# A change to a kernel

A Trainium2 kernel in raw Bass. Each change is traced through the code before it is run; then its result is given, and at the end why.

## The inputs

From the reference program:

~~~python
kernel_name = 'mk_gnn_ffn_d1_gnn_r8_426f53'
_drawn_inputs = setup_inputs
def setup_inputs(seed: int=0):
    np.random.seed(seed)
    _w = jnp.asarray
    def _rec_inputs():
        import jax
        import jax.numpy as jnp
        _gk = jax.random.key(seed)
        x = -0.0003713 + 1 * jax.random.normal(jax.random.fold_in(_gk, 1), (6250, 256), jnp.float32)
        _s = jax.random.randint(jax.random.fold_in(_gk, 2), (50000,), 0, 6250, jnp.int32)
        _d = jax.random.randint(jax.random.fold_in(_gk, 3), (50000,), 0, 6250, jnp.int32)
        _loop = jnp.arange(6250, dtype=jnp.int32)
        src = jnp.concatenate([_s, _d, _loop])
        dst = jnp.concatenate([_d, _s, _loop])
        _o = jnp.argsort(dst, stable=True)
        src = src[_o]
        dst = dst[_o]
        edge_weight = 0.00107675 + 0.999702 * jax.random.normal(jax.random.fold_in(_gk, 12), (106250,), jnp.float32)
        return (x, src, dst, edge_weight)
    x, src, dst, edge_weight = _rec_inputs()
    def _L0_gnn_setup():
        import jax, jax.numpy as jnp
        import numpy as np
        N = 6250
        NNZ = 100000
        D = 256
        key = jax.random.key(seed)
        k1, k2, k3, k4 = jax.random.split(key, 4)
        m = jax.random.normal(k1, (N, D), dtype=jnp.float32)
        row = jnp.sort(jax.random.randint(k2, (NNZ,), 0, N))
        col = jax.random.randint(k3, (NNZ,), 0, N)
        vals = jax.random.normal(k4, (NNZ,), dtype=jnp.float32)
        return {'m': m, 'row': row, 'col': col, 'vals': vals}
    _L0_gnn_all = _L0_gnn_setup()
    _L0_gnn_in = {k: v for k, v in _L0_gnn_all.items() if k in ()}
    del _L0_gnn_all
    def _L0_ffn_setup():
        import jax, jax.numpy as jnp
        import numpy as np
        TOP_K = 2
        key = jax.random.key(seed)
        ks = jax.random.split(key, 4)
        B, L, D, H, E = (8, 512, 256, 1024, 8)
        s = 0.02
        return {'x': jax.random.normal(ks[0], (B, L, D), jnp.float32), 'Wg': jax.random.normal(ks[1], (D, E), jnp.float32) * s, 'bg': jnp.zeros((E,), jnp.float32), 'W1': jax.random.normal(ks[2], (E, D, H), jnp.float32) * s, 'b1': jnp.zeros((E, H), jnp.float32), 'W2': jax.random.normal(ks[3], (E, H, D), jnp.float32) * s, 'b2': jnp.zeros((E, D), jnp.float32)}
    _L0_ffn_all = _L0_ffn_setup()
    _L0_ffn_in = {k: v for k, v in _L0_ffn_all.items() if k in ('Wg', 'bg', 'W1', 'b1', 'W2', 'b2')}
    del _L0_ffn_all
    return {'x': x, 'src': src, 'dst': dst, 'edge_weight': edge_weight, 'L0_ffn_Wg': _L0_ffn_in['Wg'], 'L0_ffn_bg': _L0_ffn_in['bg'], 'L0_ffn_W1': _L0_ffn_in['W1'], 'L0_ffn_b1': _L0_ffn_in['b1'], 'L0_ffn_W2': _L0_ffn_in['W2'], 'L0_ffn_b2': _L0_ffn_in['b2']}
def setup_inputs(seed=0):
    import zlib
    import numpy as np
    out = dict(_drawn_inputs(seed))
    spreads = {'L0_ffn_bg': (0.0, 0.672), 'L0_ffn_b1': (0.0, 0.8), 'L0_ffn_b2': (0.0, 0.474)}
    factors = {'L0_ffn_W1': 3.1, 'L0_ffn_W2': 2.886}
    for name, (base, spread) in spreads.items():
        noise = np.random.default_rng([zlib.crc32(name.encode()), seed]).standard_normal(out[name].shape)
        drawn = base * np.exp(spread * noise) if base else spread * noise
        out[name] = jnp.asarray(drawn.astype(out[name].dtype))
    for name, factor in factors.items():
        out[name] = (out[name] * factor).astype(out[name].dtype)
    return out
~~~

## The kernel

This version passes the check below. Parts that the changes do not touch are left out, as marked.

~~~python
import concourse.bass as bass
from concourse import mybir
from contextlib import ExitStack
F32 = mybir.dt.float32
F16 = mybir.dt.float16
I32 = mybir.dt.int32
U32 = mybir.dt.uint32
ALU = mybir.AluOpType
ACT = mybir.ActivationFunctionType
AX = mybir.AxisListType
P = 128
N = 6250
D = 256
E = 106250
T = -(-N // P)
# ... lines 16 to 21 stand in the diff
B = -(-(-(-E // BE)) // NBUF) * NBUF
R = B // NBUF
BF = E // BE
BR = E - BF * BE
EPS = 1e-5
NE = 8
# ... lines 28 to 32 left out
U = 2 * P
UT = U // P
EU = -(-T * P // U)
ET = EU * UT
# ... lines 37 to 42 left out
def build(nc, x, src, dst, edge_weight, Wg, bg, W1, b1, W2, b2, out):
    ctx = ExitStack()
    with ctx:
        def sb(name, shape, dt):
            return ctx.enter_context(nc.sbuf_tensor(name, shape, dt))
        def pb(name, shape, dt):
            return ctx.enter_context(nc.psum_tensor(name, shape, dt))
        def sem(name):
            return ctx.enter_context(nc.semaphore(name))
# ... lines 52 to 59 left out
        nodes = sb("nodes", [P, T, D], F32)
        token_arena = sb("token_arena", [P, T * D // 2], F32)
        normed = token_arena[:, :].bitcast(F16).rearrange("p (t d) -> p t d", t=T)
        tok32 = token_arena[:, 0:TG * D].rearrange("p (t d) -> p t d", t=TG)
# ... lines 64 to 90 left out
        ident = sb("ident", [P, P], F32)
# ... lines 92 to 95 left out
        ident16 = sb("ident16", [P, P], F16)
# ... lines 97 to 117 left out
        zero_rows = weight_arena[:, 0:(T + 1) * D]
        sums_sb = weight_arena[:, 0:2 * C * 4 * D].rearrange("p (i c t d) -> p i c t d", i=2, c=C, t=4)
# ... lines 120 to 129 left out
        tokens = sb("tokens", [P, UT, 2 * D], F16)
        xg_T = sb("xg_T", [P, 4, U], F16)
# ... lines 132 to 137 stand in the diff
        logits = sb("logits", [P, TG, NE], F32)
        top = sb("top", [P, TG, 8], F32)
        top_at = sb("top_at", [P, TG, 8], U32)
        top_f = sb("top_f", [P, TG, 8], F32)
        margin = sb("margin", [P, TG], F32)
        odds = sb("odds", [P, TG], F32)
        share1 = sb("share1", [P, TG], F32)
# ... lines 145 to 150 left out
        before = sb("before", [P, NE, TG], F32)
# ... lines 152 to 156 left out
        place_at = sb("place_at", [P, 2, TG], I32)
        record = sb("record", [P, 2, TG, 2], I32)
        n_units_i = sb("n_units_i", [P, NE], I32)
        n_units = sb("n_units", [P, NE], F32)
        n_all = sb("n_all", [P, 1], F32)
        units_of = sb("units_of", [1, NE + 1], I32)
        psum = pb("psum", [P, 8, 4, P], F32)
        bank = [psum[:, i] for i in range(8)]
# ... lines 165 to 171 stand in the diff
        count_ps = bank[3][:, 1, 0:TG * NE].rearrange("p (t e) -> p t e", e=NE)
        tokens_ps = [bank[i][:, 0:2, :].bitcast(F16).rearrange("p a (b q) -> p (a b) q", q=P) for i in (0, 1)]
        NH = 4
        hid_ps = [bank[i][:, :, :].rearrange("p (h a) b -> p h (a b)", h=2) for i in (2, 3, 6, 7)]
        y_ps = [bank[i][:, 0:2, :].rearrange("p a b -> p (a b)") for i in (4, 5)]
# ... lines 177 to 179 left out
        small_in = sem("small_in")
        pads = sem("pads")
# ... lines 182 to 187 stand in the diff
        row_flipped = sem("row_flipped")
        src_T_ok = sem("src_T_ok")
# ... lines 190 to 196 left out
        taken = sem("taken")
# ... lines 198 to 212 left out
        scattered = [sem(f"scattered{c}") for c in range(C)]
        all_scattered = sem("all_scattered")
        sums_in = [sem(f"sums_in{i}") for i in range(2)]
        summed = sem("summed")
        sum_added = sem("sum_added")
# ... lines 218 to 221 left out
        tok_ok = sem("tok_ok")
        tok_hi_ok = sem("tok_hi_ok")
        tok_lo_ok = sem("tok_lo_ok")
        tok_flipped = sem("tok_flipped")
        tok_T_ok = sem("tok_T_ok")
        gate_ok = sem("gate_ok")
# ... lines 228 to 245 left out
        listed = sem("listed")
        lists_done = sem("lists_done")
# ... lines 248 to 253 stand in the diff
        y_done = sem("y_done")
        y_biased = sem("y_biased")
        y_scattered = sem("y_scattered")
# ... lines 257 to 263 left out
        def flat(ap):
            return ap.rearrange("p o d -> p (o d)")
        def load_weights(queue, ep, i):
            for to, pairs in ((w1_sb[:, i].rearrange("p n l h -> p n (l h)"), w1_pairs),
                              (w2_sb[:, i].rearrange("p n l h d -> p n (l h d)"), w2_pairs)):
                queue.dma_start(to, pairs[bass.ds(ep * (2 * DB) + DB * i, DB), :, :].rearrange("n p h -> p n h")).then_inc(weights_in[i], 16)
            queue.dma_start(b2_sb[:, i, :], b2[bass.ds(ep * 2 + i, 1), :].rearrange("o d -> (o d)").partition_broadcast(P)).then_inc(weights_in[i], 16)
        @block.sync
        def _(sp):
# ... lines 273 to 276 left out
            sp.dma_start(nodes[0:LAST, T - 1, :], x[(T - 1) * P:N, :]).then_inc(tail_in, 16)
            x_tiles = x[0:(T - 1) * P, :].rearrange("(t p) d -> p t d", p=P)
            for g in range(G):
                lo, hi = g * TG, min((g + 1) * TG, T - 1)
                sp.dma_start(nodes[:, lo:hi, :], x_tiles[:, lo:hi, :]).then_inc(nodes_in, 16)
# ... lines 282 to 286 left out
            with sp.Fori(0, G) as g:
                sp.wait_ge(normed_ok, g + 1)
                sp.dma_start(h_tiles[:, bass.ds(g * TG, TG), :], normed[:, bass.ds(g * TG, TG), :]).then_inc(h_stored, 16)
# ... lines 290 to 300 left out
            def load_windows(r):
                for s in range(NBUF):
                    b = r * NBUF + s
                    base = sp.value_load(window_base[0:1, bass.ds(b, 1)], min_val=0, max_val=N - 1)
# ... lines 305 to 308 left out
                    with sp.Fori(0, n):
                        k = sp.snap(nw[s])
                        sp.wait_ge(window_used[s], k)
                        at = sp.snap(row, min_val=0, max_val=N - 1)
                        sp.dma_start(window[:, s, :], h_dram[bass.ds(at, P), :]).then_inc(windows_in[s], 16)
# ... lines 314 to 317 left out
            with sp.Fori(0, WP) as n:
                sp.dma_start(w_raw_sb[:, 0, :], w1_pieces[bass.ds(n, 1), :, :].rearrange("o p h -> p (o h)")).then_inc(w_raw, 16)
                sp.dma_start(w_raw_sb[:, 1, :].rearrange("p (h d) -> p h d", h=HH),
                             w2_pieces[bass.ds(n, 1), :, :, :].rearrange("o p h d -> p (o h) d")).then_inc(w_raw, 16)
                load_windows(n)
                sp.wait_ge(w_split, n + 1)
                for i, to in enumerate((w1_pairs, w2_pairs)):
                    sp.dma_start(to[bass.ds(n, 1), :, :].rearrange("o p h -> p (o h)"),
                                 w_split_sb[:, i, :, :].rearrange("p l h -> p (l h)")).then_inc(w_stored, 16)
            with sp.Fori(WP, R) as r:
                load_windows(r)
            sp.wait_ge(all_scattered, 1)
            sum_tiles = [sums[c].rearrange("(t p) d -> p t d", p=P) for c in range(C)]
            sp.dma_start(result[T * P:(T + 1) * P, :], zero_rows[:, 0:2 * D].bitcast(F32)).then_inc(spare_rows, 16)
            sp.dma_start(token_rows[T * P:(T + 1) * P, :], zero_rows[:, 0:2 * D]).then_inc(spare_rows, 16)
# ... lines 333 to 355 stand in the diff
            sp.wait_ge(units_ready, 1)
            slot_tiles = slots.rearrange("(m p) r -> p m r", p=P)
            u = sp.alloc_register("unit")
            sp.reg_mov(u, 0)
            def load_slots(first):
                v = sp.snap(u)
                sp.wait_ge(slots_taken, v)
                sp.dma_start(slot_in[:, :, :], slot_tiles[:, bass.ds(first, UT), :]).then_inc(slots_in, 16)
                sp.reg_add(u, u, 1)
            with sp.Fori(0, NE // 2) as ep:
                for i in range(2):
                    n = sp.value_load(units_of[0:1, bass.ds(ep * 2 + i, 1)], min_val=1, max_val=EU)
# ... lines 368 to 373 stand in the diff
            sp.wait_ge(stored, 16)
            for i in range(2):
                sp.wait_ge(weights_in[i], 48 * (NE // 2 + 1))
        @block.gpsimd
        def _(pool):
            nc.gpsimd.memset(zero_rows, 0.0).then_inc(zeros_ok, 1)
            nc.gpsimd.memset(zeros16[:, :], 0.0).then_inc(zeros_ok, 1)
            nc.gpsimd.memset(ident[:, :], 0.0).then_inc(zeroed, 1)
# ... lines 382 to 384 left out
            nc.gpsimd.affine_select(out=ident[:, :], in_=ident[:, :], compare_op=ALU.not_equal, fill=1.0,
                                    base=0, pattern=[[-1, P]], channel_multiplier=1).then_inc(consts, 1)
            nc.gpsimd.affine_select(out=below[:, :], in_=below[:, :], compare_op=ALU.is_gt, fill=0.0,
                                    base=0, pattern=[[1, P]], channel_multiplier=-1).then_inc(consts, 1)
            nc.gpsimd.affine_select(out=run_on[:, :, :], in_=run_on[:, :, :], compare_op=ALU.not_equal, fill=0.0,
                                    base=0, pattern=[[0, NE], [1, TG]], channel_multiplier=0).then_inc(consts, 1)
# ... lines 391 to 396 left out
            nc.gpsimd.tensor_copy(ident16[:, :], ident[:, :]).then_inc(consts, 1)
            nc.gpsimd.memset(earlier[:, :], 1.0).then_inc(zeroed, 1)
            pool.wait_ge(zeroed, 4)
            nc.gpsimd.affine_select(out=earlier[:, :], in_=earlier[:, :], compare_op=ALU.is_gt, fill=0.0,
                                    base=0, pattern=[[-1, P]], channel_multiplier=1).then_inc(consts, 1)
# ... lines 402 to 439 left out
            pool.wait_ge(listed, 16 * 2 * T)
            pool.wait_ge(tokens_stored, 16 * G)
            pool.wait_ge(sums_stored, 16 * G)
# ... lines 443 to 446 left out
            def gather_tokens(v):
                pool.wait_ge(slots_in, v * 16 + 16)
                pool.sem_inc(taken, 1)
                pool.wait_ge(tokens_flipped, v * UT)
                pool.sem_inc(taken, 1)
                for i in range(UT):
                    pool.indirect_dma_start(
                        out=tokens[:, i, :], out_offset=None, in_=token_rows,
# ... lines 455 to 463 stand in the diff
                    pool.wait_ge(y_scattered, v * (16 * UT) + 16 * i)
                    pool.sem_inc(taken, 1)
                    pool.indirect_dma_start(
                        out=result, out_offset=bass.IndirectOffsetOnAxis(ap=slot_use[:, i, 0:1], axis=0),
# ... lines 468 to 473 stand in the diff
            act.sem_inc(hid_free, NH)
# ... lines 475 to 483 stand in the diff
                    last = nc.scalar.activation(at(to, j), nodes[:, bass.ds(g * TG + j, 1), :],
                                                ACT.Identity, scale=rstd[:, j:j + 1], bias=shift[:, j:j + 1])
                last.then_inc(signal, 1)
            with act.Fori(0, G) as g:
                normalise(g, g, normed, lambda to, j: to[:, bass.ds(g * TG + j, 1), :], normed_ok)
            nw = act.alloc_register("nw")
            act.reg_mov(nw, 0)
            def evacuate_messages(r, places):
                for s in places:
                    b = r * NBUF + s
                    n = act.value_load(windows[0:1, bass.ds(b, 1)], min_val=1, max_val=T)
                    with act.Fori(0, n):
                        k = act.snap(nw)
                        for i, (lo, hi) in enumerate(((0, 4), (4, C))):
# ... lines 498 to 504 left out
                    for i in range(4):
                        hi = min(2 * i + 2, C)
                        nc.scalar.copy(messages[:, s, 2 * i:hi, :], msg_ps[:, 2 * i:hi, :]).then_inc(msg_back, 1)
            act.wait_ge(b1_ok, 1)
            nc.scalar.copy(b1_T[:, :], bank[3][:, 0, 0:NE * HB]).then_inc(b1_ok, 1)
            act.wait_ge(tables_ok, 2)
            with act.Fori(0, WP) as n:
# ... lines 512 to 514 left out
                act.wait_ge(w_stored, n * 32)
                act.sem_inc(taken, 1)
                nc.scalar.mul(w_split_sb[:, :, 0, :], w_raw_sb[:, :, :], SW).then_inc(w_hi_ok, 1)
# ... lines 518 to 536 stand in the diff
                    nc.scalar.copy(xg_T[:, :, i * P:(i + 1) * P], tokens_ps[i]).then_inc(tokens_back, 1)
            act.wait_ge(units_ready, 1)
            evacuate_tokens(0)
            u = act.alloc_register("unit")
            act.reg_mov(u, 0)
            with act.Fori(0, NE // 2) as ep:
                for w in range(2):
                    n = act.value_load(units_of[0:1, bass.ds(ep * 2 + w, 1)], min_val=1, max_val=EU)
                    with act.Fori(0, n):
# ... lines 546 to 548 left out
                        for q in range(HB // 2):
                            act.wait_ge(hid_ok, v * (HB // 2) + (q + 1))
                            act.sem_inc(taken, 1)
                            for k in range(2):
                                h = 2 * q + k
                                last = nc.scalar.activation(g32[:, h, :], hid_ps[q % NH][:, k, :], ACT.Gelu,
                                                            bias=b1_T[:, bass.ds(ep * (2 * HB) + (w * HB + h), 1)], scale=1.0 / (SX * SW))
                            last.then_inc(hid_free, 1)
# ... lines 557 to 561 left out
                    act.wait_ge(y_biased, all_units * UT)
# ... lines 563 to 567 left out
        def _(dve):
            steps = [0]
            def done(ins):
                steps[0] += 1
                ins.then_inc(dve_step, 1)
                dve.wait_ge(dve_step, steps[0])
# ... lines 574 to 576 left out
            nc.vector.memset(nodes[:, T - 1, :], 0.0).then_inc(pads, 1)
# ... lines 578 to 592 left out
            for to in (src_T, dst_T, w_T):
                for lo, hi in ((0, 4), (4, C)):
                    dve.wait_ge(flipped, n + 1)
                    nc.vector.tensor_copy(to[:, :, lo:hi].rearrange("p b c -> p c b"),
                                          flip[n % 2][:, 0:hi - lo, 0:B]).then_inc(flip_free, 1)
                    n += 1
            dve.wait_ge(row_flipped, 1)
            nc.vector.tensor_copy(window_base[:, :], bank[2][0:1, 0, 0:B]).then_inc(tables_ok, 1)
            nc.vector.tensor_scalar(windows[:, :], bank[2][0:1, 1, 0:B], 1.0, None, ALU.add).then_inc(tables_ok, 1)
# ... lines 602 to 608 stand in the diff
                dve.wait_ge(dve_step, base + 1)
                dve.sem_inc(taken, 1)
                for j in range(TG):
                    last = nc.vector.bn_aggr(mv[:, j, :], stats[:, j, :])
# ... lines 613 to 630 stand in the diff
            dve.reg_mov(nw, 0)
            def message_round(r):
                for s in range(NBUF):
                    b = r * NBUF + s
                    n = dve.value_load(windows[0:1, bass.ds(b, 1)], min_val=1, max_val=T)
# ... lines 636 to 639 left out
                    nc.vector.tensor_tensor(same[:, :, :], src_ps[:, 0:C, :],
                                            src_T[:, bass.ds(b, 1), :].rearrange("p o c -> p (o c)").unsqueeze(2).broadcast_to([P, C, P]),
                                            ALU.is_equal).then_inc(same_ok, 1)
                    with dve.Fori(0, n) as w:
                        k = dve.snap(nw)
                        nc.vector.tensor_scalar(dst_rel[:, :], flat(dst_T[:, bass.ds(b, 1), :]),
                                                base_all[:, bass.ds(b, 1)], tile_base[:, bass.ds(w, 1)],
# ... lines 647 to 651 left out
                        for c in range(C):
                            last = nc.vector.tensor_scalar(hot_w[:, c, :], lane16[:, :], dst_rel[:, c:c + 1],
                                                           w_T[:, bass.ds(b, 1), c:c + 1].rearrange("p a b -> p (a b)"),
                                                           ALU.is_equal, ALU.mult)
                        last.then_inc(hot_ok, 1)
# ... lines 657 to 661 left out
                    nc.vector.tensor_reduce(n_before[:, :], same_before[:, :, :], AX.X, ALU.add).then_inc(before_ok, 1)
                    dve.wait_ge(before_ok, b * 3 + 2)
                    nc.vector.scalar_tensor_tensor(row_rel[:, :], n_before[:, :], 0.0, flat(src_rel[:, bass.ds(b, 1), :]),
                                                   ALU.is_equal, ALU.mult).then_inc(before_ok, 1)
# ... lines 666 to 668 left out
                    nc.vector.tensor_scalar(idx[:, s, :], row_rel[:, :], spare[:, 0:1], None, ALU.add).then_inc(idx_ok, 1)
            dve.wait_ge(tables_ok, 2)
            with dve.Fori(0, WP) as r:
# ... lines 672 to 674 left out
                                               ALU.mult, ALU.subtract).then_inc(w_split, 1)
            with dve.Fori(WP, R) as r:
# ... lines 677 to 727 stand in the diff
                ro = g * 8 + 1
                dve.wait_ge(routed, ro + 1)
                nc.vector.tensor_tensor_scan(upto[:, :, :].rearrange("p e t -> p (e t)"), run_on[:, :, :].rearrange("p e t -> p (e t)"),
                                             count[:, :, :].rearrange("p e t -> p (e t)"), 0.0, ALU.mult, ALU.add).then_inc(routed, 1)
                dve.wait_ge(routed, ro + 2)
                nc.vector.tensor_tensor(before[:, :, :], upto[:, :, :], count[:, :, :], ALU.subtract)
                nc.vector.tensor_tensor(place[:, :, :], prefix_ps, expert_base[:, :, :], ALU.add).then_inc(routed, 1)
                dve.wait_ge(routed, ro + 3)
                nc.vector.tensor_tensor(before[:, :, :], before[:, :, :], carried[:, :].unsqueeze(2).broadcast_to([P, NE, TG]),
                                        ALU.add).then_inc(routed, 1)
                dve.wait_ge(routed, ro + 4)
                nc.vector.tensor_tensor(carried[:, :], carried[:, :], upto[:, :, TG - 1], ALU.add)
                nc.vector.tensor_tensor(place[:, :, :], place[:, :, :], before[:, :, :].rearrange("p e t -> p t e"),
                                        ALU.add).then_inc(routed, 1)
# ... lines 742 to 745 left out
                nc.vector.tensor_reduce(place_f[:, 0, :], place1[:, :, :], AX.X, ALU.add)
                nc.vector.tensor_reduce(place_f[:, 1, :], place2[:, :, :], AX.X, ALU.add).then_inc(routed, 1)
                dve.wait_ge(routed, ro + 7)
# ... lines 749 to 754 stand in the diff
                ins.then_inc(routed, 1)
                dve.wait_ge(routed, nrout[0])
            after(nc.vector.tensor_scalar(n_units_i[:, :], carried[:, :], float(U - 1), None, ALU.add))
            after(nc.vector.tensor_single_scalar(n_units_i[:, :], n_units_i[:, :], 8, ALU.arith_shift_right))
            after(nc.vector.tensor_copy(n_units[:, :], n_units_i[:, :]))
            after(nc.vector.tensor_scalar(n_units[:, :], n_units[:, :], 1.0, None, ALU.max))
            after(nc.vector.tensor_reduce(n_all[:, :], n_units[:, :], AX.X, ALU.add))
# ... lines 762 to 782 stand in the diff
                                                       ALU.mult, ALU.add).then_inc(y_biased, 1)
                        dve.wait_ge(y_biased, v * UT + (i + 1))
# ... lines 785 to 787 left out
        def _(pe):
            pe.wait_ge(consts, NCONST)
            n = 0
            for name, a in (("src", src_f), ("dst", dst_f), ("w", w_in)):
                pe.wait_ge(edges_f, 1 if name == "src" else 2)
                for lo, hi in ((0, 4), (4, C)):
                    if n >= 2:
                        pe.wait_ge(flip_free, n - 1)
                    for c in range(lo, hi):
                        last = nc.tensor.transpose(flip[n % 2][:, c - lo, 0:B], a[:, c * P:(c + 1) * P], ident[0:B, 0:B])
                    last.then_inc(flipped, 1)
# ... lines 799 to 801 left out
            nc.tensor.matmul(bank[2][:, 2, 0:B], ones32[0:B, :], base_diag[:, :], start=True, stop=True).then_inc(row_flipped, 1)
            pe.wait_ge(small_in, 48)
            nc.tensor.transpose(bank[3][:, 0, 0:NE * HB], b1_in[:, :], ident[0:NE * HB, 0:NE * HB]).then_inc(b1_ok, 1)
            pe.wait_ge(b1_ok, 2)
            pe.wait_ge(tables_ok, 2)
            pe.wait_ge(dve_step, 9)
# ... lines 808 to 813 left out
            def spread_sources(b):
                row = ident16[0:B, bass.ds(b, 1)].broadcast_to([B, P])
                for lo, hi in ((0, 4), (4, C)):
                    for half in range(2):
                        last = nc.tensor.matmul(src_ps[:, lo:hi, :], row, src_pair[:, half, lo * P:hi * P],
# ... lines 819 to 821 left out
            def message_round(r):
                for s in range(NBUF):
# ... lines 824 to 833 left out
                    with pe.Fori(0, n) as w:
# ... lines 835 to 840 left out
                        for c in range(C):
                            last = nc.tensor.matmul(mix_ps[:, c, :], hot_w[:, c, :], same[:, c, :], start=True, stop=True)
                            if c in (3, C - 1):
                                last.then_inc(mix_ok, 1)
                        pe.wait_ge(windows_in[s], k_s * 16 + 16)
                        pe.sem_inc(taken, 1)
                        for c in range(C):
# ... lines 848 to 850 left out
                            last = nc.tensor.matmul(msg_ps[:, c, :], mix[:, c, :], window[:, s, :], start=False, stop=False,
                                                    skip_group_check=True)
                        last.then_inc(window_used[s], 1)
# ... lines 854 to 856 left out
                    pe.sem_inc(msg_ok, 1)
                    pe.sem_inc(blocks_done, 1)
# ... lines 859 to 904 stand in the diff
            def flip_tokens(v):
                for i in range(UT):
                    pe.wait_ge(tokens_in[i], v * 16 + 16)
                    pe.sem_inc(taken, 1)
                    pe.wait_ge(tokens_back, v * UT)
                    pe.sem_inc(taken, 1)
                    for b in range(DB):
                        for half in range(2):
                            last = nc.tensor.transpose(tokens_ps[i][:, 2 * b + half, :],
                                                       tokens[:, i, half * D + b * P:half * D + (b + 1) * P], ident16[:, :])
                    last.then_inc(tokens_flipped, 1)
            flip_tokens(0)
            with pe.Fori(0, NE // 2) as ep:
                for w in range(2):
                    n = pe.value_load(units_of[0:1, bass.ds(ep * 2 + w, 1)], min_val=1, max_val=EU)
                    pe.wait_ge(weights_in[w], ep * 48 + 48)
                    pe.sem_inc(taken, 1)
                    with pe.Fori(0, n):
                        v = pe.snap(u)
                        pe.wait_ge(tokens_back, v * UT + UT)
                        pe.sem_inc(taken, 1)
                        for h in range(HB):
# ... lines 927 to 931 left out
                            for b in range(DB):
                                for wl, xl in ((0, 0), (0, 1), (1, 0)):
                                    last = nc.tensor.matmul(hid_ps[q % NH][:, h % 2, :], w1_sb[:, w, b, wl, h * P:(h + 1) * P],
                                                            xg_T[:, 2 * b + xl, :], start=(k == 0), stop=(k == 3 * DB - 1))
                                    k += 1
                            if h % 2 == 1:
                                last.then_inc(hid_ok, 1)
                        flip_tokens(v + 1)
                        pe.wait_ge(y_biased, v * UT)
                        pe.sem_inc(taken, 1)
                        for i in range(UT):
                            k = 0
                            for h in range(HB):
# ... lines 945 to 947 left out
                                for hl, wl in ((0, 0), (0, 1), (1, 0)):
                                    last = nc.tensor.matmul(y_ps[i], h_pair[:, hl, h, i * P:(i + 1) * P],
# ... lines 950 to 971 left out
~~~

## The check

Each version is built for the chip and then run in the instruction-level simulator with its race detector on. The run must end, and the outputs must be finite and agree with the reference within bounds. A version can fail by a data race, a semaphore race, a deadlock, NaN or inf, wrong values, a read of memory that it has not written, or a refusal by the build. The simulator fills memory that was never written with NaN and refuses most reads of bytes that still belong to an earlier tile. The race detector takes semaphore waits and drains, with what follows from them, as order. Queue order serves between TensorE's matmuls and transposes, except in the row-tile case below; on another engine it does not order a compute instruction's write after an earlier compute instruction's read, whatever the distance. It also counts as data races, when nothing orders them, two engines on one PSUM bank and 32-partition quadrant, reads included; two matmuls from different row tiles of one tiling mode into one bank and quadrant; and two Pool instructions in which different Q7 cores both read or both write the same 16 partitions, the cores being counted from each operand's start partition. A wait on an engine's compute instruction covers its earlier compute instructions. Most reads of SBUF or PSUM bytes last written under another tensor's name are refused, padding included.

## Change 1, to the kernel above

~~~diff
--- before.py
+++ after.py
@@ -16,6 +16,7 @@
 LAST = N - (T - 1) * P
 TG = 7
 G = T // TG
+TP = -(-TG // 2)
 C = 7
 BE = C * P
 NBUF = 3
@@ -132,6 +133,7 @@
         y32 = sb("y32", [P, UT, D], F32)
         y_out = sb("y_out", [P, UT, D], F32)
         slot_in = sb("slot_in", [P, UT, 2], I32)
+        slot_next = sb("slot_next", [P, UT, 2], I32)
         slot_use = sb("slot_use", [P, UT, 2], I32)
         slot_share = slot_use[:, :, :].bitcast(F32)
         empty_slots = sb("empty_slots", [P, LR, P, 2], I32)
@@ -165,7 +167,7 @@
         src_ps = psum[:, 0:2].rearrange("p i a b -> p (i a) b")
         mix_ps = psum[:, 2:4].rearrange("p i a b -> p (i a) b")
         msg_ps = psum[:, 4:8].rearrange("p i (j a) b -> p (i j) (a b)", j=2)
-        sum_ps = [bank[i][:, 0:2, :].rearrange("p a b -> p (a b)") for i in (4, 5)]
+        sum_ps = [bank[i][:, :, :].rearrange("p (j a) b -> p j (a b)", j=2) for i in (4, 5, 6, 7)]
         flip = bank[0:2]
         gate_ps = bank[2][:, 0, 0:TG * NE].rearrange("p (t e) -> p t e", e=NE)
         prefix_ps = bank[3][:, 0, 0:TG * NE].rearrange("p (t e) -> p t e", e=NE)
@@ -182,6 +184,7 @@
         consts = sem("consts")
         zeroed = sem("zeroed")
         dve_step = sem("dve_step")
+        gate_step = sem("gate_step")
         edges_f = sem("edges_f")
         flipped = sem("flipped")
         flip_free = sem("flip_free")
@@ -248,6 +251,7 @@
         gate_used = sem("gate_used")
         slots_in = sem("slots_in")
         slots_taken = sem("slots_taken")
+        slots_moved = sem("slots_moved")
         tokens_in = [sem(f"tokens_in{i}") for i in range(UT)]
         tokens_flipped = sem("tokens_flipped")
         tokens_back = sem("tokens_back")
@@ -333,23 +337,26 @@
             sp.wait_ge(spare_rows, 32)
             result_tiles = result.rearrange("(t p) d -> p t d", p=P)
             token_tiles = token_rows.rearrange("(t p) d -> p t d", p=P)
-            def load_sums(g):
+            def load_sums(g, again=True):
                 for i, (at, n) in enumerate(((0, 4), (4, 3))):
-                    sp.wait_ge(summed, g * TG + at)
-                    sp.sem_inc(taken, 1)
+                    if again:
+                        sp.wait_ge(summed, g * TP - 2 * (1 - i))
+                        sp.sem_inc(taken, 1)
                     for c in range(C):
                         sp.dma_start(sums_sb[:, i, c, 0:n, :], sum_tiles[c][:, bass.ds(g * TG + at, n), :]).then_inc(sums_in[i], 16)
             def store_tokens(g):
                 sp.wait_ge(tok_lo_ok, g + 1)
                 sp.dma_start(token_tiles[:, bass.ds(g * TG, TG), :], tok_pair[:, :, :, :].rearrange("p t l d -> p t (l d)")).then_inc(tokens_stored, 16)
                 sp.dma_start(result_tiles[:, bass.ds(g * TG, TG), :], nodes[:, bass.ds(g * TG, TG), :]).then_inc(sums_stored, 16)
-            load_sums(0)
-            with sp.Fori(1, G) as g:
-                load_sums(g)
-                store_tokens(g - 1)
+            load_sums(0, again=False)
+            load_sums(1)
+            with sp.Fori(0, G - 2) as g:
+                store_tokens(g)
+                load_sums(g + 2)
+            store_tokens(G - 2)
             store_tokens(G - 1)
             sp.wait_ge(w_stored, 32 * WP)
-            sp.wait_ge(summed, T)
+            sp.wait_ge(summed, G * TP)
             for i in range(2):
                 load_weights(sp, 0, i)
             sp.wait_ge(lists_done, 1)
@@ -368,6 +375,7 @@
                     with sp.Fori(0, n) as k:
                         load_slots(ep * (2 * ET) + k * UT + ET * i)
             load_slots(0)
+            load_slots(UT)
             sp.wait_ge(all_added, 1)
             sp.dma_start(out.rearrange("n d -> (n d)").rearrange("(a b c) -> a b c", a=16, b=25),
                          result[0:N, :].rearrange("n d -> (n d)").rearrange("(a b c) -> a b c", a=16, b=25)).then_inc(stored, 16)
@@ -455,9 +463,10 @@
                         in_offset=bass.IndirectOffsetOnAxis(ap=slot_in[:, i, 0:1], axis=0),
                     ).then_inc(tokens_in[i], 16)
             gather_tokens(0)
+            gather_tokens(1)
             n = pool.value_load(units_of[0:1, NE:NE + 1], min_val=NE, max_val=UMAX)
             with pool.Fori(0, n) as v:
-                gather_tokens(v + 1)
+                gather_tokens(v + 2)
                 for i in range(UT):
                     pool.wait_ge(y_done, v * UT + (i + 1))
                     pool.sem_inc(taken, 1)
@@ -468,6 +477,8 @@
                         in_=y_out[:, i, :], in_offset=None, compute_op=ALU.add,
                     ).then_inc(y_scattered, 16)
             pool.wait_ge(y_scattered, n * (16 * UT))
+            for i in range(UT):
+                pool.wait_ge(tokens_in[i], n * 16 + 32)
             pool.sem_inc(all_added, 1)
         @block.scalar
         def _(act):
@@ -475,9 +486,12 @@
             act.wait_ge(zeros_ok, 1)
             for c in range(C):
                 act.dma_start(sums[c].rearrange("(p t) d -> p (t d)", p=P), zero_rows).then_inc(sums_zero, 16)
-            def normalise(g, seen, to, at, signal):
+            def deviation(seen):
                 act.wait_ge(moments, seen + 1)
                 nc.scalar.activation(dev[:, :], mv[:, :, 1], ACT.Sqrt).then_inc(dev_ok, 1)
+            def normalise(g, seen, to, at, signal, with_deviation=True):
+                if with_deviation:
+                    deviation(seen)
                 act.wait_ge(scale_ok, seen + 1)
                 act.sem_inc(taken, 1)
                 for j in range(TG):
@@ -518,19 +532,31 @@
                 evacuate_messages(n, range(NBUF - 1, NBUF))
             with act.Fori(WP, R) as r:
                 evacuate_messages(r, range(NBUF))
-            with act.Fori(0, G) as g:
+            def split_tokens(g):
                 act.wait_ge(tokens_stored, g * 16)
                 act.sem_inc(taken, 1)
-                normalise(g, g + G, tok32, lambda to, j: to[:, j:j + 1, :], tok_ok)
                 act.wait_ge(tok_ok, g + 1)
                 nc.scalar.mul(tok_pair[:, :, 0, :], tok32[:, :, :], SX).then_inc(tok_hi_ok, 1)
-                for i in range(TG // 2 + 1):
-                    act.wait_ge(tok_flipped, g * 4 + (i + 1))
+                for i in range(TP):
+                    act.wait_ge(tok_flipped, g * TP + (i + 1))
                     n = 2 if 2 * i + 1 < TG else 1
                     nc.scalar.copy(tok_T[:, i % 2, 0:n, :, :],
                                    flip[i % 2][:, 0:2 * n, :].rearrange("p (j b) q -> p j b q", j=n)).then_inc(tok_T_ok, 1)
+            def odds_of(g):
                 act.wait_ge(margin_ok, g + 1)
                 nc.scalar.activation(odds[:, :], margin[:, :], ACT.Exp).then_inc(odds_ok, 1)
+            def at(to, j):
+                return to[:, j:j + 1, :]
+            normalise(0, G, tok32, at, tok_ok)
+            with act.Fori(0, G - 1) as g:
+                split_tokens(g)
+                deviation(g + G + 1)
+                odds_of(g)
+                act.wait_ge(tok_lo_ok, g + 1)
+                act.sem_inc(taken, 1)
+                normalise(g + 1, g + G + 1, tok32, at, tok_ok, with_deviation=False)
+            split_tokens(G - 1)
+            odds_of(G - 1)
             def evacuate_tokens(v):
                 for i in range(UT):
                     act.wait_ge(tokens_flipped, v * UT + (i + 1))
@@ -602,7 +628,7 @@
             done(nc.vector.tensor_copy(base_all[:, :], bank[2][:, 2, 0:B]))
             dve.wait_ge(flip_free, 6)
             done(nc.vector.tensor_scalar(src_rel[:, :, :], src_T[:, :, :], spare[:, 0:1], None, ALU.subtract))
-            def moments_of(g, seen, base):
+            def moments_of(g, base):
                 for j in range(TG):
                     last = nc.vector.bn_stats(stats[:, j, :], flat(nodes[:, bass.ds(g * TG + j, 1), :]))
                 last.then_inc(dve_step, 1)
@@ -613,18 +639,20 @@
                 last.then_inc(dve_step, 1)
                 dve.wait_ge(dve_step, base + 2)
                 nc.vector.tensor_scalar(mv[:, :, 1], mv[:, :, 1], EPS, None, ALU.add).then_inc(moments, 1)
+            def scale_of(seen, base):
                 dve.wait_ge(dev_ok, seen + 1)
                 nc.vector.reciprocal(rstd[:, :], dev[:, :]).then_inc(dve_step, 1)
-                dve.wait_ge(dve_step, base + 3)
+                dve.wait_ge(dve_step, base + 1)
                 nc.vector.scalar_tensor_tensor(shift[:, :], mv[:, :, 0], -1.0, rstd[:, :], ALU.mult, ALU.mult).then_inc(dve_step, 1)
-                dve.wait_ge(dve_step, base + 4)
+                dve.wait_ge(dve_step, base + 2)
                 dve.sem_inc(scale_ok, 1)
             dve.wait_ge(tail_in, 16)
             base = steps[0]
             with dve.Fori(0, G) as g:
                 dve.wait_ge(nodes_in, g * 16 + 16)
                 dve.sem_inc(taken, 1)
-                moments_of(g, g, g * 4 + base)
+                moments_of(g, g * 4 + base)
+                scale_of(g, g * 4 + (base + 2))
                 dve.wait_ge(normed_ok, g + 1)
             base += 4 * G
             nw = dve.alloc_register("nw")
@@ -677,51 +705,53 @@
                 message_round(r)
             dve.wait_ge(small_in, 48)
             nc.vector.memset(carried[:, :], 0.0).then_inc(routed, 1)
-            GS = 4 + 7
-            with dve.Fori(0, G) as g:
-                for j in range(TG):
-                    dve.wait_ge(summed, g * TG + (j + 1))
+            def add_sums(g):
+                for i in range(TP):
+                    dve.wait_ge(summed, g * TP + (i + 1))
                     dve.sem_inc(taken, 1)
-                    xt = flat(nodes[:, bass.ds(g * TG + j, 1), :])
-                    nc.vector.tensor_tensor(xt, sum_ps[j % 2], xt, ALU.add).then_inc(sum_added, 1)
-                dve.wait_ge(sum_added, g * TG + TG)
+                    n = min(2, TG - 2 * i)
+                    xt = nodes[:, bass.ds(g * TG + 2 * i, n), :]
+                    nc.vector.tensor_tensor(xt, sum_ps[i][:, 0:n, :], xt, ALU.add).then_inc(sum_added, 1)
+                dve.wait_ge(sum_added, g * TP + TP)
                 dve.sem_inc(taken, 1)
-                at = g * GS + base
-                moments_of(g, g + G, at)
+                moments_of(g, g * 4 + base)
+            def split_tokens(g):
                 dve.wait_ge(tok_hi_ok, g + 1)
                 nc.vector.scalar_tensor_tensor(tok_pair[:, :, 1, :], tok32[:, :, :], SX, tok_pair[:, :, 0, :],
                                                ALU.mult, ALU.subtract).then_inc(tok_lo_ok, 1)
+            def choose(g):
                 dve.wait_ge(gate_ok, g + 1)
                 nc.vector.tensor_tensor(logits[:, :, :], gate_ps, bg_all[:, :].unsqueeze(1).broadcast_to([P, TG, NE]),
-                                        ALU.add).then_inc(dve_step, 1)
-                dve.wait_ge(dve_step, at + 5)
+                                        ALU.add).then_inc(gate_step, 1)
+                dve.wait_ge(gate_step, g * 7 + 1)
                 dve.sem_inc(logits_ok, 1)
                 for j in range(TG):
                     last = nc.vector.max(top[:, j, :], logits[:, j, :])
-                last.then_inc(dve_step, 1)
-                dve.wait_ge(dve_step, at + 6)
+                last.then_inc(gate_step, 1)
+                dve.wait_ge(gate_step, g * 7 + 2)
                 dve.sem_inc(taken, 1)
                 for j in range(TG):
                     last = nc.vector.max_index(top_at[:, j, :], top[:, j, :], logits[:, j, :])
-                last.then_inc(dve_step, 1)
+                last.then_inc(gate_step, 1)
                 nc.vector.tensor_tensor(margin[:, :], top[:, :, 1], top[:, :, 0], ALU.subtract).then_inc(margin_ok, 1)
-                dve.wait_ge(dve_step, at + 7)
-                nc.vector.tensor_copy(top_f[:, :, :], top_at[:, :, :]).then_inc(dve_step, 1)
-                dve.wait_ge(dve_step, at + 8)
+                dve.wait_ge(gate_step, g * 7 + 3)
+                nc.vector.tensor_copy(top_f[:, :, :], top_at[:, :, :]).then_inc(gate_step, 1)
+                dve.wait_ge(gate_step, g * 7 + 4)
                 nc.vector.tensor_tensor(hot1[:, :, :], expert_lane[:, :, :], top_f[:, :, 0:1].broadcast_to([P, TG, NE]), ALU.is_equal)
                 nc.vector.tensor_tensor(hot2[:, :, :], expert_lane[:, :, :], top_f[:, :, 1:2].broadcast_to([P, TG, NE]),
-                                        ALU.is_equal).then_inc(dve_step, 1)
-                dve.wait_ge(dve_step, at + 9)
+                                        ALU.is_equal).then_inc(gate_step, 1)
+                dve.wait_ge(gate_step, g * 7 + 5)
                 nc.vector.tensor_tensor(chosen[:, :, :], hot1[:, :, :], hot2[:, :, :], ALU.add).then_inc(chosen_ok, 1)
+            def place_tokens(g):
                 dve.wait_ge(listed, g * (16 * 2 * TG))
                 dve.wait_ge(odds_ok, g + 1)
-                nc.vector.tensor_scalar(share1[:, :], odds[:, :], 1.0, None, ALU.add).then_inc(dve_step, 1)
-                dve.wait_ge(dve_step, at + 10)
+                nc.vector.tensor_scalar(share1[:, :], odds[:, :], 1.0, None, ALU.add).then_inc(gate_step, 1)
+                dve.wait_ge(gate_step, g * 7 + 6)
                 dve.sem_inc(taken, 1)
                 share = record[:, :, :, 1].bitcast(F32)
-                nc.vector.reciprocal(share[:, 0, :], share1[:, :]).then_inc(dve_step, 1)
+                nc.vector.reciprocal(share[:, 0, :], share1[:, :]).then_inc(gate_step, 1)
                 nc.vector.tensor_copy(record[:, :, :, 0], token_id[:, bass.ds(g * TG, TG)].unsqueeze(1).broadcast_to([P, 2, TG]))
-                dve.wait_ge(dve_step, at + 11)
+                dve.wait_ge(gate_step, g * 7 + 7)
                 nc.vector.tensor_tensor(share[:, 1, :], odds[:, :], share[:, 0, :], ALU.mult)
                 dve.wait_ge(prefix_ok, g + 1)
                 nc.vector.tensor_copy(count[:, :, :], count_ps.rearrange("p t e -> p e t")).then_inc(routed, 1)
@@ -749,6 +779,17 @@
                 nc.vector.tensor_copy(place_at[:, :, :], place_f[:, :, :]).then_inc(routed, 1)
                 dve.wait_ge(routed, ro + 8)
                 dve.sem_inc(places_ok, 1)
+            add_sums(0)
+            scale_of(G, base + 2)
+            with dve.Fori(0, G - 1) as g:
+                split_tokens(g)
+                add_sums(g + 1)
+                choose(g)
+                scale_of(g + (G + 1), g * 4 + (base + 6))
+                place_tokens(g)
+            split_tokens(G - 1)
+            choose(G - 1)
+            place_tokens(G - 1)
             nrout = [8 * G + 1]
             def after(ins):
                 nrout[0] += 1
@@ -762,21 +803,29 @@
             nc.vector.tensor_copy(units_of[0:1, 0:NE], n_units[0:1, :])
             after(nc.vector.tensor_copy(units_of[0:1, NE:NE + 1], n_all[0:1, :]))
             dve.sem_inc(units_ready, 1)
+            def take_slots(v):
+                for i in range(UT):
+                    dve.wait_ge(tokens_in[i], v * 16 + 16)
+                    dve.sem_inc(taken, 1)
+                nc.vector.tensor_copy(slot_next[:, :, :], slot_in[:, :, :]).then_inc(slots_taken, 1)
+            take_slots(0)
             u = dve.alloc_register("unit")
             dve.reg_mov(u, 0)
             with dve.Fori(0, NE) as e:
                 n = dve.value_load(units_of[0:1, bass.ds(e, 1)], min_val=1, max_val=EU)
                 with dve.Fori(0, n):
                     v = dve.snap(u)
-                    for i in range(UT):
-                        dve.wait_ge(tokens_in[i], v * 16 + 16)
-                        dve.sem_inc(taken, 1)
-                    dve.wait_ge(y_scattered, v * (16 * UT))
-                    nc.vector.tensor_copy(slot_use[:, :, :], slot_in[:, :, :]).then_inc(slots_taken, 1)
                     for q in range(HB // 2):
                         dve.wait_ge(h_hi_ok, v * (HB // 2) + (q + 1))
                         nc.vector.scalar_tensor_tensor(h_pair[:, 1, 2 * q:2 * q + 2, :], g32[:, 2 * q:2 * q + 2, :], SH,
                                                        h_pair[:, 0, 2 * q:2 * q + 2, :], ALU.mult, ALU.subtract).then_inc(h_lo_ok, 1)
+                    dve.wait_ge(slots_taken, v + 1)
+                    dve.sem_inc(taken, 1)
+                    dve.wait_ge(y_scattered, v * (16 * UT))
+                    nc.vector.tensor_copy(slot_use[:, :, :], slot_next[:, :, :]).then_inc(slots_moved, 1)
+                    dve.wait_ge(slots_moved, v + 1)
+                    dve.sem_inc(taken, 1)
+                    take_slots(v + 1)
                     for i in range(UT):
                         dve.wait_ge(y_ok, v * UT + (i + 1))
                         nc.vector.scalar_tensor_tensor(y32[:, i, :], y_ps[i], 1.0 / (SH * SW), flat(b2_sb[:, bass.ds(e % 2, 1), :]),
@@ -859,46 +908,55 @@
             with pe.Fori(0, R) as r:
                 message_round(r)
             pe.wait_ge(src_ok, B + 1)
-            with pe.Fori(0, G) as g:
-                for j in range(TG):
-                    if j in (0, 4):
-                        pe.wait_ge(sums_in[j // 4], g * (16 * C) + 16 * C)
-                        pe.sem_inc(taken, 1)
-                    pe.wait_ge(sum_added, g * TG + (j - 1)) if j else pe.wait_ge(sum_added, g * TG)
+            def add_pair(g, i):
+                if i == 0:
+                    pe.wait_ge(sum_added, g * TP)
                     pe.sem_inc(taken, 1)
-                    for c in range(C):
-                        last = nc.tensor.matmul(sum_ps[j % 2], ident16[:, :], sums_sb[:, j // 4, c, j % 4, :],
-                                                start=(c == 0), stop=(c == C - 1))
-                    last.then_inc(summed, 1)
+                if i in (0, 2):
+                    pe.wait_ge(sums_in[i // 2], g * (16 * C) + 16 * C)
+                    pe.sem_inc(taken, 1)
+                n = min(2, TG - 2 * i)
+                for c in range(C):
+                    last = nc.tensor.matmul(sum_ps[i][:, 0:n, :], ident16[:, :],
+                                            sums_sb[:, i // 2, c, 2 * (i % 2):2 * (i % 2) + n, :], start=(c == 0), stop=(c == C - 1))
+                last.then_inc(summed, 1)
+            def route(g, meanwhile):
                 pe.wait_ge(tok_ok, g + 1)
                 pe.sem_inc(taken, 1)
                 pe.wait_ge(logits_ok, g)
                 pe.sem_inc(taken, 1)
                 def gate(i):
-                    pe.wait_ge(tok_T_ok, g * 4 + (i + 1))
+                    pe.wait_ge(tok_T_ok, g * TP + (i + 1))
                     pe.sem_inc(taken, 1)
                     for j in range(2 * i, min(2 * i + 2, TG)):
                         for b in range(DB):
                             last = nc.tensor.matmul(gate_ps[:, j, :], tok_T[:, i % 2, j % 2, b, :], wg_sb[:, b, :],
                                                     start=(b == 0), stop=(b == DB - 1))
                     return last
-                for i in range(TG // 2 + 1):
+                for i in range(TP):
                     if i >= 2:
                         gate(i - 2)
                     elif i == 0:
-                        pe.wait_ge(tok_T_ok, g * 4)
+                        pe.wait_ge(tok_T_ok, g * TP)
                         pe.sem_inc(taken, 1)
                     for j in range(2 * i, min(2 * i + 2, TG)):
                         for b in range(DB):
-                            last = nc.tensor.transpose(flip[i % 2][:, 2 * (j % 2) + b, :], tok32[:, j, b * P:(b + 1) * P], ident[:, :])
+                            last = nc.tensor.transpose(flip[i % 2][:, 2 * (j % 2) + b, :],
+                                                       tok32[:, j, b * P:(b + 1) * P], ident[:, :])
                     last.then_inc(tok_flipped, 1)
-                gate(TG // 2 - 1)
-                gate(TG // 2).then_inc(gate_ok, 1)
+                    meanwhile(i)
+                gate(TP - 2)
+                gate(TP - 1).then_inc(gate_ok, 1)
                 pe.wait_ge(chosen_ok, g + 1)
                 pe.sem_inc(taken, 1)
                 every = chosen[:, :, :].rearrange("p t e -> p (t e)")
                 nc.tensor.matmul(bank[3][:, 0, 0:TG * NE], below[:, :], every, start=True, stop=True)
                 nc.tensor.matmul(bank[3][:, 1, 0:TG * NE], ones16[:, :], every, start=True, stop=True).then_inc(prefix_ok, 1)
+            for i in range(TP):
+                add_pair(0, i)
+            with pe.Fori(0, G - 1) as g:
+                route(g, lambda i: add_pair(g + 1, i))
+            route(G - 1, lambda i: None)
             pe.wait_ge(units_ready, 1)
             u = pe.alloc_register("unit")
             pe.reg_mov(u, 0)
~~~

### Trace

1. Hunks in order.
- `TP = -(-TG // 2)`: 4 pairs per group. T = 49, TG = 7, G = 7.
- New `slot_next` [P, UT, 2] I32, with UT = 2: 16 bytes per partition.
- `sum_ps`: four whole banks 4 to 7, each viewed as [P, 2, 256].
- New semaphores `gate_step` and `slots_moved`.
- SP: `load_sums` waits on pair counts; the closing wait is `summed >= G * TP`; an extra `load_slots(UT)`.
- Pool: gathers run two units ahead, and `tokens_in` is awaited at the end.
- ACT: `normalise` is split into `deviation` and the rest; the group loop is skewed.
- DVE: `moments_of` and `scale_of` are split; the routing loop is skewed; `gate_step` takes seven counts from `dve_step`; slots go `slot_in` -> `slot_next` -> `slot_use`.
- PE: `add_pair(g + 1, i)` is interleaved with `route(g)`.

2. Operands of the pair sums. For i = 0, 1, 2, n = 2; for i = 3, n = min(2, 7 - 6) = 1. The output `sum_ps[i][:, 0:n, :]` is at most 512 fp32 values, exactly one 2 KiB bank, and the Trainium skill's PSUM page allows one bank per matmul. The moving operand `sums_sb[:, i // 2, c, 2 * (i % 2):2 * (i % 2) + n, :]` selects half 0 tiles 0-1, 2-3, half 1 tiles 0-1, then tile 2. Those are tiles 0-1, 2-3, 4-5, 6 of the group, matching the loads (0, 4) and (4, 3). DVE adds into `nodes[:, bass.ds(g * TG + 2 * i, n), :]`, the same tiles, and has one PSUM input. `start=(c == 0)` clears bits of a bank holding only this pair. Legal.

3. Can PE write a bank of 4 to 7 while DVE reads it? Inside a group each pair has its own bank, and DVE reads it after `summed >= g * TP + (i + 1)`. The next write comes from `add_pair(g + 1, 0)`, which waits `sum_added >= (g + 1) * TP`: 4 for group 1, 24 for group 6. All four reads of the previous group are counted there. Bank 6 and 7 as `msg_ps` were last read by ACT; sums loads follow `all_scattered`, so the messages had left PSUM. The later `hid_ps` use of 6 and 7 follows `chosen_ok >= 7`, which DVE increments after `add_sums(6)`.

4. `sums_sb` reuse. Group 1 half 0 waits `summed >= 1 * 4 - 2 = 2`, half 1 waits 4. At SP trip g = 0, `load_sums(2)` waits 6 and 8; at trip 4, `load_sums(6)` waits 22 and 24. Each value is exactly the pairs that read that half last. `sums_in[i]` then receives the next 7 * 16 only after PE has waited for the previous full count, so no wait can be met by mixed increments. Weights reuse the arena after `summed >= 28`.

5. Does the SP order deadlock? It issues loads 0 and 1, then for g = 0..4 store g and load g + 2, then stores 5 and 6. PE in `route(g)` needs group g + 1's sums; that load is issued after store g - 1, whose `tok_lo_ok >= g` is already reachable. `load_sums(g + 2)` half 1 needs all pairs of group g + 1, made inside `route(g)` without needing store g. ACT's `split_tokens(g)` needs store g - 1, which sits behind `load_sums(g)`, needing only group g - 1's pairs. No cycle.

6. ACT against DVE for one middle group. ACT: `split_tokens(g)`, `deviation(g + G + 1)`, `odds_of(g)`, `normalise(g + 1)`. DVE: `split_tokens(g)`, `add_sums(g + 1)`, `choose(g)`, `scale_of(g + G + 1)`, `place_tokens(g)`. `deviation` needs `moments >= g + G + 2`, from `add_sums(g + 1)`; that needs PE pairs, which sit between transposes that wait for ACT's copies, and those copies precede `deviation`. `choose` needs `gate_ok`, which needs those copies. `odds_of` needs `margin_ok` from `choose`; `scale_of` needs `dev_ok`, already given; `normalise` needs `scale_ok`. `place_tokens` needs `odds_ok`, given before `normalise`. All forward.

7. `dve_step` values. The first phase uses +1, +2 in `moments_of(g, g * 4 + base)` and +3, +4 in `scale_of` with `base + 2`. After `base += 4 * G`: `add_sums(0)` gives 1, 2; `scale_of(G, base + 2)` 3, 4; `add_sums(1)` 5, 6; `scale_of(G + 1, base + 6)` 7, 8. At g = 5 it is 25, 26 then 27, 28. Exact. `gate_step` gets five in `choose` and two in `place_tokens`: 7 per group, waits g * 7 + 1 to g * 7 + 7. `routed` still has eight per group after the memset, so `nrout = 8 * G + 1` stands.

8. Buffers that live longer because of the skew. Could `add_sums(g + 1)` overwrite `mv` early? The previous `scale_of` waits `dev_ok` (ACT's read) and its second `dve_step` count (its own read of means). `rstd` and `shift` are rewritten after `dev_ok`, later on ACT than the previous `normalise`, and also after `tok_hi_ok`. `dev` is rewritten by ACT after the earlier `scale_ok` wait.

9. `tok32` is rewritten by `normalise(g + 1)`. PE's transposes ended by the `tok_flipped` waits in `split_tokens(g)`. DVE's read ended by `tok_lo_ok >= g + 1`; that also orders ACT's own earlier `mul` read, since DVE waited `tok_hi_ok`. ACT queue order alone would not serve here, but this chain does. `tok_pair` high halves wait for `tokens_stored`; low halves follow `tok_hi_ok`.

10. Banks 2 and 3. PE's next gate writes wait `logits_ok`; the next prefix writes wait `chosen_ok >= g + 2`, issued by DVE after `place_tokens(g)` read bank 3. `odds` is rewritten after `margin_ok >= g + 2`, again after `place_tokens(g)`. `margin` is rewritten after the `odds_ok` wait. `hot1`, `hot2`, `top` are guarded by later `gate_step` or `routed` waits.

11. Slot counts. With n units, SP makes n + 2 loads, Pool n + 2 gathers (0, 1, then v + 2), DVE n + 1 takes. The last load waits `slots_taken >= n + 1`, reached by `take_slots(n)`. The final Pool wait `n * 16 + 32` equals (n + 2) * 16. `load_slots(UT)` reads expert 0's second unit, within its region of ET = 50 tiles; the code filling `slots` is left out.

12. Does Pool's `gather_tokens(v + 2)` block the scatter DVE needs? It needs load v + 2, hence `take_slots(v + 1)`, which needs `y_scattered >= v * 32` (scatters through unit v - 1, issued in Pool's previous trip) and `tokens_in` for v + 1, gathered earlier. It also needs flips through v + 1, which PE does before the y matmuls of unit v. Before the loop, gather 1 needs `take_slots(0)` and `flip_tokens(0)`, both issued before their loops. On the last trip, gather n + 1 needs flip n and take n, both in trip n - 1. No cycle.

13. Slot data hazards. `slot_in` is overwritten only after take v, which waited both gathers and whose copy carries `slots_taken`. `slot_use` is copied after `slots_taken >= v + 1` (the write of `slot_next`) and `y_scattered >= v * 32` (Pool's index reads and, through `y_done`, DVE's share reads). `slot_next` is overwritten after `slots_moved >= v + 1`. The unit carried is v at both ends: no shift by one.

14. Both parts close. The riskiest new access is PE's write of banks 4 to 7 for the next group beside DVE's adds, closed by `pe.wait_ge(sum_added, g * TP)`; next is the `slot_next` overwrite, closed by `dve.wait_ge(slots_moved, v + 1)`. Hidden waits in the unit loop are the remaining doubt. The forecast is a pass.

Verdict before the run: it passes the check (chance of passing: 88 in 100).

### Result

The version passed the check.

## Why change 1 passed

A near version failed with a data race:

~~~text
RaceCondition: Single-core race (core 0)
READ(slot_next) without proper synchronization with prior op WRITE(slot_next) which is DVE instruction #2136, but this READ is only synchronized with DVE instructions through #2135.
Prior Instruction I-3097 : DVE TensorCopy out=[dt.int32@slot_next_set:[[4, 128], [1, 4]]] in=[dt.int32@slot_in_set:[[4, 128], [1, 4]]]  update:S[slots_taken]++1
Current Instruction I-3145 : DVE TensorCopy wait:S[y_scattered]>=R[DVE_tmp_3142] out=[dt.int32@slot_use_set:[[4, 128], [1, 4]]] in=[dt.int32@slot_next_set:[[4, 128], [1, 4]]]  update:S[slots_moved]++1
~~~

From that version to this one:

~~~diff
--- before.py
+++ after.py
@@ -820,6 +820,10 @@
                         nc.vector.scalar_tensor_tensor(h_pair[:, 1, 2 * q:2 * q + 2, :], g32[:, 2 * q:2 * q + 2, :], SH,
                                                        h_pair[:, 0, 2 * q:2 * q + 2, :], ALU.mult, ALU.subtract).then_inc(h_lo_ok, 1)
+                    dve.wait_ge(slots_taken, v + 1)
+                    dve.sem_inc(taken, 1)
                     dve.wait_ge(y_scattered, v * (16 * UT))
                     nc.vector.tensor_copy(slot_use[:, :, :], slot_next[:, :, :]).then_inc(slots_moved, 1)
+                    dve.wait_ge(slots_moved, v + 1)
+                    dve.sem_inc(taken, 1)
                     take_slots(v + 1)
                     for i in range(UT):
~~~

The change puts `slot_next` between `slot_in` and `slot_use`, so one DVE copy writes it and a later DVE copy reads it. The easiest break is there: both copies sit on one engine, and queue order does not make the first one's data visible. The Trainium skill's VectorE page says the DRAIN does not make a same-engine read-after-write safe and names a semaphore as a remedy.

This version holds because `dve.wait_ge(slots_taken, v + 1)` precedes the copy to `slot_use`. `take_slots` increments `slots_taken` once per unit, so v + 1 means the copy for unit v has completed.

The near version lacks that wait. Its message pairs the TensorCopy that updates `slots_taken` (I-3097) with the TensorCopy from `slot_next` to `slot_use` (I-3145), which waits only on `y_scattered`. The read is synchronized through DVE instruction #2135, while the write is #2136.

The other added wait, `dve.wait_ge(slots_moved, v + 1)`, orders the read of `slot_next` before `take_slots(v + 1)` overwrites it, and the write of `slot_use` before later uses of it. By the check's stated rule, queue order on DVE does not order a write after an earlier read. No run shows that half failing alone (not run).

On a chip. No chip run of this version is shown, and a pass in the simulator leaves that open.

The trace in hindsight. Step 13 decided it: it names both waits, `slots_taken >= v + 1` and `slots_moved >= v + 1`, and what each orders. Step 14 ranked PE's bank writes first and the `slot_next` overwrite second; the run of the near version failed on the read of `slot_next`, which step 13 had closed.

The counts recompute: 28 pairs, `dve_step` 25 to 28 at g = 5, seven `gate_step` per group, n + 2 loads and n + 1 takes. 

Step 2's bank-wide output, step 5's and step 12's cycles are settled for the simulator by the pass. Step 11 left the filling of `slots` open, and step 14 left the hidden waits in the unit loop open; the pass settles both for the checked input.

To carry over. When a change adds a staging buffer that one DVE instruction writes and another reads, look for a wait that covers the writer (on its own increment or a later DVE compute instruction's) or an explicit drain before the read, and one that covers the reader before the next overwrite.
